# A change to a kernel

A Trainium2 kernel in Tile for eight cores. Each change is traced through the code before it is run; then its result is given, and at the end why.

## The inputs

From the reference program:

~~~python
kernel_name = 'mk_flamingo_gated_d1_seqx_r4_421739'
~~~

The reference program's inputs, by name, type and shape, before any split over the cores:

~~~text
x: bfloat16 [2, 1024, 256]
ctx_1024: bfloat16 [2, 77, 256]
fside_BxS2_0: bfloat16 [2, 77]
g_xattn: bfloat16 [1]
g_ffn: bfloat16 [1]
L0_xattn_Wq: bfloat16 [256, 1024]
L0_xattn_Wk: bfloat16 [256, 1024]
L0_xattn_Wv: bfloat16 [256, 1024]
L0_xattn_Wo: bfloat16 [1024, 256]
L0_ffn_wr: bfloat16 [256, 8]
L0_ffn_br: bfloat16 [8]
L0_ffn_w1: bfloat16 [8, 256, 1024]
L0_ffn_b1: bfloat16 [8, 1024]
L0_ffn_w2: bfloat16 [8, 1024, 256]
L0_ffn_b2: bfloat16 [8, 256]
~~~

## The kernel

This version passes the check below.

~~~python
import concourse.bass as bass
from concourse import mybir
from concourse.libnrt import CoreAddress, get_dma_mask_from_physical
from concourse.masks import make_identity
from concourse.replica_groups import logical_to_physical_core_id
F32 = mybir.dt.float32
BF = mybir.dt.bfloat16
I32 = mybir.dt.int32
F16 = mybir.dt.float16
U32 = mybir.dt.uint32
ALU = mybir.AluOpType
ACT = mybir.ActivationFunctionType
AX = mybir.AxisListType
EPS = 1e-5
def input_shard_spec():
    return {
        "x": ("core_a", ("core_b", "hbm"), None),
        "ctx_1024": ("core_a", None, None),
        "fside_BxS2_0": ("core_a", None),
    }
def kernel(tc, ins, outs):
    nc = tc.nc
    x = ins["x"][0]
    ctx = ins["ctx_1024"][0]
    S = 77
    with tc.sbuf_pool(name="sb", bufs=1) as sb, tc.psum_pool(name="ps", bufs=8) as ps, tc.manual_schedule():
        uid = [0]
        def T(shape, dt, name):
            return sb.tile(shape, dt, name=name)
        zz = T([128, 256], BF, "zz")
        def PB(dt=F32, warm=0):
            uid[0] += 1
            p = ps.tile([128, 512 if dt == F32 else 1024], dt, name=f"ps{uid[0]}", tag="ps")
            o = p[:].bitcast(F32) if dt == BF else p[:]
            for _ in range(warm):
                nc.tensor.matmul(o[:, 0:256], lhsT=zz[:, 0:128], rhs=zz[:], start=True, stop=True)
            return p
        def fill(n):
            PB(F32, n)
        xb = T([128, 2, 256], BF, "xb")
        cb = T([S, 256], BF, "cb")
        Wq = T([128, 2, 1024], BF, "Wq")
        Wk = T([128, 2, 1024], BF, "Wk")
        Wv = T([128, 2, 1024], BF, "Wv")
        Wo = T([128, 8, 256], BF, "Wo")
        W1 = T([128, 8, 2, 1024], BF, "W1")
        W2K = [(0, 6), (6, 8)]
        W2 = [T([128, 8, k1 - k0, 256], BF, f"W2{k0}") for k0, k1 in W2K]
        ind = T([S, 1], BF, "ind")
        wr = T([128, 2, 8], BF, "wr")
        br = T([128, 8], BF, "br")
        b1 = T([8, 1024], BF, "b1")
        b2 = T([8, 256], BF, "b2")
        gx = T([128, 2], BF, "gx")
        wkv = ins["L0_xattn_Wk"].rearrange("(k p) f -> p k f", p=128)
        wqv = ins["L0_xattn_Wq"].rearrange("(k p) f -> p k f", p=128)
        nc.sync.dma_start(out=xb[:], in_=x.rearrange("(t p) f -> p t f", p=128))
        nc.scalar.dma_start(out=Wk[:, :, 0:512], in_=wkv[:, :, 0:512])
        nc.sync.dma_start(out=cb[:], in_=ctx)
        nc.scalar.dma_start(out=Wq[:, :, 0:512], in_=wqv[:, :, 0:512])
        nc.sync.dma_start(out=Wk[:, :, 512:1024], in_=wkv[:, :, 512:1024])
        nc.sync.dma_start(out=Wq[:, :, 512:1024], in_=wqv[:, :, 512:1024])
        nc.scalar.preload_act_table(ACT.Exp)
        nc.sync.dma_start(out=ind[:], in_=ins["fside_BxS2_0"][0].rearrange("(p o) -> p o", o=1))
        nc.sync.dma_start(out=Wv[:], in_=ins["L0_xattn_Wv"].rearrange("(k p) f -> p k f", p=128))
        nc.sync.dma_start(out=wr[:], in_=ins["L0_ffn_wr"].rearrange("(k p) e -> p k e", p=128))
        nc.sync.dma_start(out=Wo[:], in_=ins["L0_xattn_Wo"].rearrange("(j p) f -> p j f", p=128))
        small = [
            (gx[:, 0:1], ins["g_xattn"][None, :].to_broadcast([128, 1])),
            (gx[:, 1:2], ins["g_ffn"][None, :].to_broadcast([128, 1])),
            (br[:], ins["L0_ffn_br"][None, :].to_broadcast([128, 8])),
            (b1[:], ins["L0_ffn_b1"][:, :]),
            (b2[:], ins["L0_ffn_b2"][:, :]),
        ]
        for e in range(8):
            nc.sync.dma_start(out=W1[:, e], in_=ins["L0_ffn_w1"][e].rearrange("(k p) f -> p k f", p=128))
            if e < len(small):
                nc.sync.dma_start(out=small[e][0], in_=small[e][1])
        for h, (k0, k1) in enumerate(W2K):
            for e in range(8):
                nc.sync.dma_start(out=W2[h][:, e], in_=ins["L0_ffn_w2"][e, k0 * 128:k1 * 128, :].rearrange("(k p) h -> p k h", p=128))
        nc.vector.memset(zz[:], 0.0)
        ident = T([128, 128], BF, "ident")
        make_identity(nc, ident[:])
        mhalf = T([128, 2], F32, "mhalf")
        nc.vector.memset(mhalf[:], -0.5)
        nmx = [T([128, 128], BF, f"nmx{i}") for i in range(2)]
        for t in nmx:
            nc.vector.memset(t[:], 0.0)
        vb = [T([S, 8, 65], BF, f"vb{n}") for n in range(2)]
        for t in vb:
            nc.vector.memset(t[:, :, 64:65], 1.0)
        ones = T([128, 128], BF, "ones")
        nc.vector.memset(ones[:], 1.0)
        sel = T([128, 8, S], BF, "sel")
        nc.vector.memset(sel[:], 0.0)
        E8 = T([8, 512], BF, "E8")
        nc.vector.memset(E8[:], 0.0)
        mv1 = [T([128, 2], F32, f"mv1{i}") for i in range(2)]
        st1 = [T([128, 6], F32, f"st1{i}") for i in range(2)]
        rs1 = [T([128, 1], F32, f"rs1{i}") for i in range(2)]
        ve1 = [T([128, 1], F32, f"ve1{i}") for i in range(2)]
        for i in range(2):
            nc.vector.bn_stats(out=st1[i][:], in_=xb[:, i])
            nc.vector.bn_aggr(out=mv1[i][:], in_=st1[i][:])
            nc.vector.tensor_scalar(out=ve1[i][:], in0=mv1[i][:, 1:2], scalar1=EPS, scalar2=None, op0=ALU.add)
            nc.gpsimd.tensor_tensor(out=rs1[i][:], in0=ve1[i][:], in1=mhalf[:, 0:1], op=ALU.pow)
        for s in range(2):
            v = sel[64 * s:64 * s + 64]
            nc.gpsimd.affine_select(out=v, in_=v, pattern=[[-1, 8], [0, S]], compare_op=ALU.not_equal, fill=1.0, base=0, channel_multiplier=1)
        triU = T([128, 128], BF, "triU")
        nc.gpsimd.memset(triU[:], 1.0)
        nc.gpsimd.affine_select(out=triU[:], in_=triU[:], pattern=[[1, 128]], compare_op=ALU.is_gt, fill=0.0, base=0, channel_multiplier=-1)
        iota = T([128, 8, 64], F16, "iota")
        nc.gpsimd.iota(iota[:], [[256, 8], [1, 64]], base=0, channel_multiplier=0, allow_small_or_imprecise_dtypes=True)
        iota8 = T([128, 8], F32, "iota8")
        nc.gpsimd.iota(iota8[:], [[1, 8]], base=0, channel_multiplier=0, allow_small_or_imprecise_dtypes=True)
        base = T([128, 2, 8], BF, "base")
        nc.gpsimd.iota(base[:], [[0, 2], [2, 8]], base=0, channel_multiplier=0, allow_small_or_imprecise_dtypes=True)
        e8v = E8[:].rearrange("p (e c) -> p e c", e=8)
        nc.gpsimd.affine_select(out=e8v, in_=e8v, pattern=[[-1, 8], [0, 64]], compare_op=ALU.not_equal, fill=1.0, base=0, channel_multiplier=1)
        iotaO = T([128, 2, 64], F16, "iotaO")
        nc.gpsimd.iota(iotaO[:], [[0, 2], [1, 64]], base=64, channel_multiplier=0, allow_small_or_imprecise_dtypes=True)
        pieces = [(i, h) for i in range(2) for h in range(2)]
        every = [T([64, 7, 256], BF, f"every{i}{h}") for i, h in pieces]
        thr = T([128, 3, 8], F32, "thr")
        nc.gpsimd.iota(thr[:], [[64, 3], [0, 8]], base=64, channel_multiplier=0, allow_small_or_imprecise_dtypes=True)
        identf = T([128, 128], F32, "identf")
        wrf = T([128, 2, 8], F32, "wrf")
        nc.gpsimd.tensor_copy(out=identf[:], in_=ident[:])
        nc.gpsimd.tensor_copy(out=wrf[:], in_=wr[:])
        for t in every[0:2]:
            nc.gpsimd.memset(t[:], 0.0)
        xn = [T([128, 256], BF, f"xn{i}") for i in range(2)]
        xnT = [T([128, 2, 128], BF, f"xnT{i}") for i in range(2)]
        cT = T([128, 2, S], BF, "cT")
        qT = {(i, a): T([128, 4, 128], BF, f"qT{i}{a}") for i in range(2) for a in range(2)}
        kT = [T([128, 4, S], BF, f"kT{b}") for b in range(2)]
        indf = T([S, 1], F32, "indf")
        tg = T([128, 2], F32, "tg")
        pc = PB(BF, 14)
        for k in range(2):
            nc.tensor.transpose(pc[:, k * 80:k * 80 + S], cb[:, k * 128:(k + 1) * 128], ident[0:S, 0:S])
        nc.scalar.copy(out=cT[:], in_=pc[:, 0:160].rearrange("p (k s) -> p k s", k=2)[:, :, 0:S])
        def ln1(i):
            nc.vector.tensor_scalar(out=xn[i][:], in0=xb[:, i], scalar1=mv1[i][:, 0:1], scalar2=rs1[i][:], op0=ALU.subtract, op1=ALU.mult)
            px = PB(BF)
            for k in range(2):
                nc.tensor.transpose(px[:, k * 128:k * 128 + 128], xn[i][:, k * 128:(k + 1) * 128], ident[:])
            nc.vector.tensor_copy(out=xnT[i][:], in_=px[:, 0:256].rearrange("p (k t) -> p k t", k=2))
        def kproj(b):
            p = PB()
            for j in range(4):
                for k in range(2):
                    nc.tensor.matmul(p[:, j * S:j * S + S], lhsT=Wk[:, k, (4 * b + j) * 128:(4 * b + j + 1) * 128], rhs=cT[:, k, :], start=(k == 0), stop=(k == 1))
            nc.scalar.copy(out=kT[b][:].rearrange("p j s -> p (j s)"), in_=p[:, 0:4 * S])
        def qproj(i, a):
            p = PB()
            for j in range(4):
                for k in range(2):
                    nc.tensor.matmul(p[:, j * 128:j * 128 + 128], lhsT=Wq[:, k, (4 * a + j) * 128:(4 * a + j + 1) * 128], rhs=xnT[i][:, k, :], start=(k == 0), stop=(k == 1))
            nc.scalar.copy(out=qT[i, a][:].rearrange("p j t -> p (j t)"), in_=p[:])
        pV = {}
        def vproj(n):
            pV[n] = PB()
            for k in range(2):
                nc.tensor.matmul(pV[n][0:S], lhsT=cT[:, k, :], rhs=Wv[:, k, n * 512:(n + 1) * 512], start=(k == 0), stop=(k == 1))
        def vout(n):
            nc.vector.tensor_scalar(out=vb[n][:, :, 0:64], in0=pV[n][0:S].rearrange("p (h d) -> p h d", d=64), scalar1=indf[:], scalar2=None, op0=ALU.mult)
        def q_of(i, a, jj, s):
            return qT[i, a][64 * s:64 * s + 64, jj, :]
        def k_of(a, jj, s):
            return kT[a][64 * s:64 * s + 64, jj, :]
        nmT = [T([128, 128], BF, f"nmT{i}") for i in range(2)]
        def rowmax(i, a, w=0):
            p = [PB(), PB(F32, w)]
            for jj in range(4):
                for s in range(2):
                    nc.tensor.matmul(p[s][:, jj * S:jj * S + S], lhsT=q_of(i, a, jj, s), rhs=k_of(a, jj, s), start=True, stop=True)
            for s in range(2):
                nc.vector.tensor_reduce(out=nmx[i][:, 64 * s + 4 * a:64 * s + 4 * a + 4], in_=p[s][:, 0:4 * S].rearrange("p (j s) -> p j s", s=S), axis=AX.X, op=ALU.max, negate=True)
        def nmt(i, w=0):
            pt = PB(BF, w)
            nc.tensor.transpose(pt[:, 0:128], nmx[i][:], ident[:])
            nc.scalar.copy(out=nmT[i][:], in_=pt[:, 0:128])
        pT = {(i, a, s): T([S, 4, 128], BF, f"pT{i}{a}{s}") for i in range(2) for a in range(2) for s in range(2)}
        psc = {}
        def score(i, a, w=0):
            psc[i, a] = p = [PB(), PB(F32, w)]
            for jj in range(4):
                for s in range(2):
                    nc.tensor.matmul(p[s][0:S, jj * 128:jj * 128 + 128], lhsT=k_of(a, jj, s), rhs=q_of(i, a, jj, s), start=(jj == 0), stop=False)
        def expo(i, a):
            p = psc[i, a]
            for jj in range(4):
                for s in range(2):
                    r = slice(64 * s, 64 * s + 64)
                    nc.tensor.matmul(p[s][0:S, jj * 128:jj * 128 + 128], lhsT=sel[r, 4 * a + jj, :], rhs=nmT[i][r, :], start=False, stop=(jj == 3))
            for s in range(2):
                nc.scalar.activation(pT[i, a, s][:].rearrange("p j t -> p (j t)"), p[s][0:S], ACT.Exp, scale=0.125)
        cx = {(i, a): T([128, 4, 2, 64], BF, f"cx{i}{a}") for i in range(2) for a in range(2)}
        rc = {(i, a, s): T([128, 4], F32, f"rc{i}{a}{s}") for i in range(2) for a in range(2) for s in range(2)}
        cxT = {(i, a): T([128, 4, 128], BF, f"cxT{i}{a}") for i in range(2) for a in range(2)}
        x2 = [T([128, 256], F32, f"x2{i}") for i in range(2)]
        def pv(i, a):
            p = [PB(), PB()]
            for s in range(2):
                for jj in range(4):
                    nc.tensor.matmul(p[s][:, jj * 65:jj * 65 + 65], lhsT=pT[i, a, s][:, jj, :], rhs=vb[a][:, 2 * jj + s, :], start=True, stop=True)
            v = [p[s][:, 0:260].rearrange("p (h d) -> p h d", d=65) for s in range(2)]
            for s in range(2):
                nc.vector.reciprocal(out=rc[i, a, s][:], in_=v[s][:, :, 64])
            for s in range(2):
                nc.vector.tensor_tensor(out=cx[i, a][:, :, s, :], in0=v[s][:, :, 0:64], in1=rc[i, a, s][:, :, None].to_broadcast([128, 4, 64]), op=ALU.mult)
        def cxt(i, a, halves=False):
            pt = PB(BF)
            for j in range(4):
                nc.tensor.transpose(pt[:, j * 128:(j + 1) * 128], cx[i, a][:, j].rearrange("p s d -> p (s d)"), ident[:])
            v = cxT[i, a][:].rearrange("p j t -> p (j t)")
            if halves:
                nc.scalar.copy(out=v[:, 0:256], in_=pt[:, 0:256])
                nc.vector.tensor_copy(out=v[:, 256:512], in_=pt[:, 256:512])
            else:
                nc.scalar.copy(out=v, in_=pt[:, 0:512])
        def pair(shape, dt, name):
            return [T(shape, dt, f"{name}{i}") for i in range(2)]
        mv, st, rs, ve = pair([128, 2], F32, "mv"), pair([128, 6], F32, "st"), pair([128, 1], F32, "rs"), pair([128, 1], F32, "ve")
        nmr, tsc, sc, m8 = pair([128, 1], F32, "nmr"), pair([128, 8], F32, "tsc"), pair([128, 8], F32, "sc"), pair([128, 8], F32, "m8")
        i8, oh, jk, code = pair([128, 8], U32, "i8"), pair([128, 8], BF, "oh"), pair([128, 8], F32, "jk"), pair([128, 1], F32, "code")
        xh, xl, xn2, P = pair([128, 256], BF, "xh"), pair([128, 256], BF, "xl"), pair([128, 256], BF, "xn2_"), pair([128, 512], BF, "P")
        x2T = pair([128, 2, 128], F32, "x2T")
        cs = T([128, 8], F32, "cs")
        pw, pu, pc2 = {}, {}, {}
        ohT = T([8, 256], BF, "ohT")
        b2g = T([8, 256], BF, "b2g")
        def wo(i, a):
            if a == 0:
                pw[i] = PB()
            for j in range(4):
                nc.tensor.matmul(pw[i][:, 0:256], lhsT=cxT[i, a][:, j], rhs=Wo[:, 4 * a + j, :], start=(a == 0 and j == 0), stop=(a == 1 and j == 3))
        def wo_out(i):
            nc.vector.scalar_tensor_tensor(out=x2[i][:], in0=pw[i][:, 0:256], scalar=tg[:, 0:1], in1=xb[:, i], op0=ALU.mult, op1=ALU.add)
        def ln2(i, step):
            if step == 0:
                nc.vector.bn_stats(out=st[i][:], in_=x2[i][:])
            elif step == 1:
                nc.vector.bn_aggr(out=mv[i][:], in_=st[i][:])
            else:
                nc.vector.tensor_scalar(out=ve[i][:], in0=mv[i][:, 1:2], scalar1=EPS, scalar2=None, op0=ALU.add)
                nc.gpsimd.tensor_tensor(out=rs[i][:], in0=ve[i][:], in1=mhalf[:, 0:1], op=ALU.pow)
        def route_t(i):
            pt = PB()
            for k in range(2):
                nc.tensor.transpose(pt[:, k * 128:(k + 1) * 128], x2[i][:, k * 128:(k + 1) * 128], identf[:])
            nc.scalar.copy(out=x2T[i][:].rearrange("p k t -> p (k t)"), in_=pt[:, 0:256])
        def route_u(i):
            pu[i] = u = PB()
            for k in range(2):
                nc.tensor.matmul(u[:, 0:8], lhsT=x2T[i][:, k], rhs=wrf[:, k, :], start=(k == 0), stop=(k == 1))
        def aff(i, step):
            if step == 0:
                nc.vector.tensor_scalar(out=nmr[i][:], in0=mv[i][:, 0:1], scalar1=rs[i][:], scalar2=-1.0, op0=ALU.mult, op1=ALU.mult)
            elif step == 1:
                nc.gpsimd.tensor_scalar(out=xn2[i][:], in0=x2[i][:], scalar1=rs[i][:], scalar2=nmr[i][:], op0=ALU.mult, op1=ALU.add)
            else:
                nc.vector.scalar_tensor_tensor(out=tsc[i][:], in0=cs[:], scalar=nmr[i][:], in1=br[:], op0=ALU.mult, op1=ALU.add)
        def pick(i, step):
            if step == 0:
                nc.vector.scalar_tensor_tensor(out=sc[i][:], in0=pu[i][:, 0:8], scalar=rs[i][:], in1=tsc[i][:], op0=ALU.mult, op1=ALU.add)
            elif step == 1:
                nc.vector.max(out=m8[i][:], in_=sc[i][:])
            elif step == 2:
                nc.vector.max_index(out=i8[i][:], in_max=m8[i][:], in_values=sc[i][:])
            else:
                nc.vector.tensor_scalar(out=oh[i][:], in0=iota8[:], scalar1=i8[i][:, 0:1], scalar2=None, op0=ALU.is_equal)
        def route_c(i):
            pc2[i] = c = PB()
            nc.tensor.matmul(c[:, 0:8], lhsT=ones[:], rhs=base[:, 0], start=True, stop=False)
            if i:
                nc.tensor.matmul(c[:, 0:8], lhsT=ones[:], rhs=oh[0][:], start=False, stop=False)
            nc.tensor.matmul(c[:, 0:8], lhsT=triU[:], rhs=oh[i][:], start=False, stop=True)
        def slot(i, step):
            if step == 0:
                nc.vector.scalar_tensor_tensor(out=jk[i][:], in0=pc2[i][:, 0:8], scalar=1.0, in1=oh[i][:], op0=ALU.mult, op1=ALU.mult, accum_out=code[i][:])
            else:
                nc.vector.tensor_scalar(out=P[i][:], in0=iota[:].rearrange("p e c -> p (e c)"), scalar1=code[i][:], scalar2=None, op0=ALU.is_equal)
        PT = pair([128, 4, 128], BF, "PT")
        def slot_t(i):
            pt = PB(BF)
            for g in range(4):
                nc.tensor.transpose(pt[:, g * 128:g * 128 + 128], P[i][:, g * 128:(g + 1) * 128], ident[:])
            nc.scalar.copy(out=PT[i][:].rearrange("p g t -> p (g t)"), in_=pt[:, 0:512])
        po = {}
        def residual_t():
            pt = PB(BF)
            for i in range(2):
                nc.tensor.transpose(pt[0:8, i * 128:(i + 1) * 128], oh[i][:], ident[:])
            nc.scalar.copy(out=ohT[:], in_=pt[0:8, 0:256])
        def split(i, step):
            if step == 0:
                nc.scalar.copy(out=xh[i][:], in_=x2[i][:])
            else:
                nc.gpsimd.tensor_tensor(out=xl[i][:], in0=x2[i][:], in1=xh[i][:], op=ALU.subtract)
        def residual(i, step):
            if step == 0:
                po[i] = PB()
                nc.tensor.matmul(po[i][:, 0:256], lhsT=ident[:], rhs=xh[i][:], start=True, stop=False)
            elif step == 1:
                nc.tensor.matmul(po[i][:, 0:256], lhsT=ident[:], rhs=xl[i][:], start=False, stop=False)
            else:
                if i == 0:
                    po[i] = PB()
                nc.tensor.matmul(po[i][:, 0:256], lhsT=ohT[:, i * 128:(i + 1) * 128], rhs=b2g[:], start=(i == 0), stop=False)
        fill(2)
        ln1(0)
        fill(1)
        kproj(0)
        qproj(0, 0)
        ln1(1)
        kproj(1)
        qproj(0, 1)
        rowmax(0, 0)
        qproj(1, 0)
        rowmax(0, 1)
        qproj(1, 1)
        nc.scalar.copy(out=indf[:], in_=ind[:])
        rowmax(1, 0)
        score(0, 0)
        nmt(0)
        rowmax(1, 1)
        expo(0, 0)
        score(0, 1)
        vproj(0)
        nmt(1)
        expo(0, 1)
        score(1, 0)
        vout(0)
        expo(1, 0)
        vproj(1)
        vout(1)
        pv(0, 0)
        nc.scalar.activation(tg[:], gx[:], ACT.Tanh)
        score(1, 1)
        expo(1, 1)
        pv(0, 1)
        cxt(0, 0)
        pv(1, 0)
        pv(1, 1)
        cxt(0, 1)
        wo(0, 0)
        wo(0, 1)
        cxt(1, 0)
        wo_out(0)
        cxt(1, 1, True)
        pcs = PB()
        for k in range(2):
            nc.tensor.matmul(pcs[:, 0:8], lhsT=ones[:], rhs=wr[:, k, :], start=(k == 0), stop=(k == 1))
        wo(1, 0)
        b1T = T([128, 8, 8], F32, "b1T")
        pb = PB(BF)
        for f in range(8):
            nc.tensor.transpose(pb[:, 8 * f:8 * f + 8], b1[:, f * 128:(f + 1) * 128], ident[0:8, 0:8])
        wo(1, 1)
        route_t(0)
        nc.scalar.copy(out=b1T[:].rearrange("p f e -> p (f e)"), in_=pb[:, 0:64])
        ln2(0, 0)
        nc.vector.tensor_copy(out=cs[:], in_=pcs[:, 0:8])
        ln2(0, 1)
        ln2(0, 2)
        wo_out(1)
        ln2(1, 0)
        aff(0, 0)
        ln2(1, 1)
        ln2(1, 2)
        aff(0, 2)
        aff(0, 1)
        fill(4)
        route_t(1)
        route_u(0)
        route_u(1)
        nc.scalar.preload_act_table(ACT.Gelu)
        pick(0, 0)
        pick(0, 1)
        pick(0, 2)
        pick(0, 3)
        fill(3)
        split(1, 0)
        route_c(0)
        aff(1, 0)
        aff(1, 1)
        split(1, 1)
        aff(1, 2)
        pick(1, 0)
        pick(1, 1)
        slot(0, 0)
        pick(1, 2)
        pick(1, 3)
        slot(0, 1)
        residual(1, 0)
        fill(3)
        route_c(1)
        pg = [PB(), PB()]
        for k in range(2):
            nc.tensor.matmul(pg[k][:], lhsT=xn2[0][:, k * 128:(k + 1) * 128], rhs=P[0][:], start=True, stop=False)
        pn = PB()
        for i in range(2):
            nc.tensor.matmul(pn[:, 0:8], lhsT=ones[:], rhs=oh[i][:], start=(i == 0), stop=(i == 1))
        slot(1, 0)
        slot(1, 1)
        v24 = T([128, 3, 8], F32, "v24")
        cm = T([128, 8], F32, "cm")
        ce = T([128, 8], U32, "ce")
        more = T([128, 1], I32, "more")
        nc.vector.tensor_tensor(out=v24[:], in0=pn[:, None, 0:8].to_broadcast([128, 3, 8]), in1=thr[:], op=ALU.subtract)
        nc.vector.max(out=cm[:], in_=v24[:].rearrange("p j e -> p (j e)"))
        nc.vector.max_index(out=ce[:], in_max=cm[:], in_values=v24[:].rearrange("p j e -> p (j e)"))
        nc.vector.tensor_scalar(out=more[:], in0=cm[:, 1:2], scalar1=0.0, scalar2=None, op0=ALU.is_gt)
        residual_t()
        xsT = [[T([128, 256], BF, f"xsT{k}{h}") for h in range(2)] for k in range(2)]
        for k in range(2):
            nc.tensor.matmul(pg[k][:], lhsT=xn2[1][:, k * 128:(k + 1) * 128], rhs=P[1][:], start=False, stop=True)
        for h in range(2):
            nc.scalar.copy(out=xsT[0][h][:], in_=pg[0][:, h * 256:h * 256 + 256])
            nc.vector.tensor_copy(out=xsT[1][h][:], in_=pg[1][:, h * 256:h * 256 + 256])
        nc.vector.tensor_scalar(out=b2g[:], in0=b2[:], scalar1=tg[0:8, 1:2], scalar2=None, op0=ALU.mult)
        slot_t(0)
        residual(1, 1)
        class Block:
            def __init__(self, n, bank=None):
                self.n, self.bank = n, bank
                self.ef, self.oe = T([128, 1], F32, f"ef{n}"), T([128, 8], F32, f"oe{n}")
                self.c, self.P = pair([128, 1], F32, f"c{n}_"), pair([128, 128], BF, f"P{n}_")
                self.b = [T([128, 8, 8 >> m], F32, f"b{n}{m}") for m in range(4)]
                self.xs = T([128, 2, 64], BF, f"xs{n}")
                self.PT = T([128, 2, 128], BF, f"PT{n}_")
                self.h, self.hp = T([128, 8, 64], BF, f"h{n}"), T([128, 8, 64], F32, f"hp{n}")
                self.W1 = T([128, 2, 1024], BF, f"W1{n}")
                self.W2 = [T([128, k1 - k0, 256], BF, f"W2{n}{k0}") for k0, k1 in W2K]
                self.y = T([128, 256], BF, f"y{n}")
            def find(self, eng):
                eng.tensor_copy(out=self.ef[:], in_=ce[:, self.n:self.n + 1])
                self.e = ce
                sh = self.ef
                if self.n:
                    j, e, sh = (T([128, 1], F32, f"{v}{self.n}") for v in ("j", "e", "sh"))
                    g = T([128, 1], F32, f"g{self.n}")
                    self.e = T([128, 8], U32, f"eu{self.n}")
                    eng.tensor_scalar(out=g[:], in0=self.ef[:], scalar1=8.0, scalar2=None, op0=ALU.is_ge)
                    eng.tensor_scalar(out=j[:], in0=self.ef[:], scalar1=16.0, scalar2=g[:], op0=ALU.is_ge, op1=ALU.add)
                    eng.tensor_scalar(out=g[:], in0=j[:], scalar1=-8.0, scalar2=self.ef[:], op0=ALU.mult, op1=ALU.add)
                    eng.tensor_copy(out=self.ef[:], in_=g[:])
                    eng.tensor_copy(out=self.e[:, self.n:self.n + 1], in_=g[:])
                    eng.tensor_scalar(out=sh[:], in0=j[:], scalar1=0.25, scalar2=g[:], op0=ALU.mult, op1=ALU.add)
                for i in range(2):
                    eng.tensor_scalar(out=self.c[i][:], in0=sh[:], scalar1=-256.0, scalar2=code[i][:], op0=ALU.mult, op1=ALU.add)
                    eng.tensor_scalar(out=self.P[i][:], in0=iotaO[:].rearrange("p s c -> p (s c)"), scalar1=self.c[i][:], scalar2=None, op0=ALU.is_equal)
                eng.tensor_scalar(out=self.oe[:], in0=iota8[:], scalar1=self.ef[:], scalar2=None, op0=ALU.is_equal)
                eng.tensor_tensor(out=self.b[0][:], in0=b1T[:], in1=self.oe[:, None, :].to_broadcast([128, 8, 8]), op=ALU.mult)
                for n in range(3):
                    m = 4 >> n
                    eng.tensor_tensor(out=self.b[n + 1][:], in0=self.b[n][:, :, 0:m], in1=self.b[n][:, :, m:2 * m], op=ALU.add)
            def psum(self, dt=F32):
                if self.bank is None:
                    return PB(dt)
                return self.bank if dt == F32 else self.bank[:].bitcast(dt)
            def gather(self):
                p = self.psum()
                for k in range(2):
                    for i in range(2):
                        nc.tensor.matmul(p[:, 64 * k:64 * k + 64], lhsT=xn2[i][:, k * 128:(k + 1) * 128], rhs=self.P[i][:, 0:64], start=(k == 0 and i == 0), stop=(k == 1 and i == 1))
                nc.scalar.copy(out=self.xs[:].rearrange("p k c -> p (k c)"), in_=p[:, 0:128])
                pt = self.psum(BF)
                for i in range(2):
                    nc.tensor.transpose(pt[:, 128 * i:128 * i + 128], self.P[i][:], ident[:])
                nc.scalar.copy(out=self.PT[:].rearrange("p k c -> p (k c)"), in_=pt[:, 0:256])
            def copy_w1(self):
                self.ev = nc.vector.value_load(self.e[0:1, self.n:self.n + 1], min_val=0, max_val=7)
                nc.vector.tensor_copy(out=self.W1[:], in_=W1[:, bass.ds(self.ev, 1)].rearrange("p o k f -> p (o k) f"))
            def copy_w2(self, h):
                nc.vector.tensor_copy(out=self.W2[h][:], in_=W2[h][:, bass.ds(self.ev, 1)].rearrange("p o k h -> p (o k) h"))
            def w1(self):
                p = self.psum()
                for f in range(8):
                    for k in range(2):
                        nc.tensor.matmul(p[:, 64 * f:64 * f + 64], lhsT=self.W1[:, k, f * 128:(f + 1) * 128], rhs=self.xs[:, k], start=(f == 0 and k == 0), stop=(f == 7 and k == 1))
                nc.vector.tensor_tensor(out=self.hp[:], in0=p[:].rearrange("p (e c) -> p e c", e=8), in1=self.b[3][:].to_broadcast([128, 8, 64]), op=ALU.add)
                nc.scalar.activation(self.h[:], self.hp[:], ACT.Gelu)
            def w2(self, half):
                if half == 0:
                    self.py = self.psum()
                k0, k1 = W2K[half]
                for k in range(k0, k1, 2):
                    for s in range(2):
                        nc.tensor.matmul(self.py[64 * s:64 * s + 64, 0:256], lhsT=self.h[:, k + s], rhs=self.W2[half][:, k + s - k0], start=(k == 0), stop=(k == 6))
                if half:
                    nc.scalar.activation(self.y[:], self.py[:, 0:256], ACT.Copy, scale=tg[:, 1:2])
            def back(self):
                back([self.PT[:, i] for i in range(2)], self.y)
        blk = Block(0)
        blk.find(nc.gpsimd)
        for t in every[2:4]:
            nc.gpsimd.memset(t[:], 0.0)
        hT = [T([128, 512], BF, f"hT{f}") for f in range(8)]
        hp = [T([128, 512], F32, f"hp{f}") for f in range(8)]
        for f in range(8):
            p = PB()
            for e in range(8):
                for k in range(2):
                    nc.tensor.matmul(p[:, 64 * e:64 * e + 64], lhsT=W1[:, e, k, f * 128:(f + 1) * 128], rhs=xsT[k][e // 4][:, 64 * (e % 4):64 * (e % 4) + 64], start=(e == 0 and k == 0), stop=(e == 7 and k == 1))
            if f == 4:
                blk.gather()
            nc.vector.tensor_tensor(out=hp[f][:].rearrange("p (e c) -> p e c", e=8), in0=p[:].rearrange("p (e c) -> p e c", e=8), in1=b1T[:, f, :, None].to_broadcast([128, 8, 64]), op=ALU.add)
            nc.scalar.activation(hT[f][:], hp[f][:], ACT.Gelu)
            if f == 3:
                blk.copy_w1()
            if f == 0:
                for i in range(2):
                    residual(i, 2)
            if f == 1:
                slot_t(1)
        blk.w1()
        blk.copy_w2(0)
        yb = [T([128, 256], BF, f"yb{g}") for g in range(4)]
        py = [PB() for g in range(4)]
        def w2(k, g):
            for s in range(2):
                nc.tensor.matmul(py[g][64 * s:64 * s + 64, 0:256], lhsT=hT[k][:, g * 128 + 64 * s:g * 128 + 64 * s + 64], rhs=W2[k // 6][:, 2 * g + s, k % 6], start=(k == 0), stop=(k == 7))
        fo = [T([128, 256], BF, f"fo{i}") for i in range(2)]
        def back(pt, y, last=False):
            for i in range(2):
                for s in range(2):
                    nc.tensor.matmul(po[i][64 * s:64 * s + 64, 0:256], lhsT=pt[i][:, 64 * s:64 * s + 64], rhs=y[:], start=False, stop=last)
        def slots(g):
            back([PT[i][:, g] for i in range(2)], yb[g], last=(g == 3))
        for g in range(4):
            for k in range(6):
                w2(k, g)
        blk.w2(0)
        for g in range(4):
            for k in range(6, 8):
                w2(k, g)
            if g == 1:
                blk.copy_w2(1)
            if g % 2:
                nc.vector.tensor_scalar(out=yb[g][:], in0=py[g][:, 0:256], scalar1=tg[:, 1:2], scalar2=None, op0=ALU.mult)
            else:
                nc.scalar.activation(yb[g][:], py[g][:, 0:256], ACT.Copy, scale=tg[:, 1:2])
            if g > 1:
                slots(g - 2)
            if g == 2:
                blk.w2(1)
        slots(2)
        blk.back()
        with tc.If(nc.values_load(more[0:1, 0:1], engines=[mybir.EngineType.PE, mybir.EngineType.DVE, mybir.EngineType.Activation]) > 0, preferred_fallthrough_block=False):
            bank = PB()
            for n in (1, 2):
                rare = Block(n, bank)
                rare.find(nc.vector)
                rare.gather()
                rare.copy_w1()
                rare.w1()
                for half in range(2):
                    rare.copy_w2(half)
                    rare.w2(half)
                rare.back()
        slots(3)
        nc.vector.tensor_tensor(out=fo[0][:], in0=po[0][:, 0:256], in1=x2[0][:], op=ALU.add)
        nc.scalar.copy(out=fo[1][:], in_=po[1][:, 0:256])
        rows = outs[0][:, :, :].flatten_outer_dims()
        ov = rows.rearrange("(r t p) f -> p r t f", p=128, t=2)
        oh4 = rows.rearrange("(r t h p) f -> h p r t f", p=64, t=2, h=2)
        with tc.collective(replica_groups=[list(range(8))], shared_outs=[t[:] for t in every], sems=4) as cc:
            for arm in tc.SwitchCoreId([mybir.EngineType.Pool], n=128):
                rank = arm.logical % 8
                first = logical_to_physical_core_id(arm.logical - rank)
                if rank:
                    to = CoreAddress.from_physical(first)
                    mask = get_dma_mask_from_physical(arm.pa.phys, first)
                    for n, (i, h) in enumerate(pieces):
                        cc.remote_dma(every[n][:, rank - 1], fo[i][64 * h:64 * h + 64, :], remote_sem=cc.sems[n], pid=to.pnc, routing_id=to.rid, dma_engine_mask=mask)
                else:
                    total = sum(bin(get_dma_mask_from_physical(logical_to_physical_core_id(arm.logical + r), arm.pa.phys)).count("1") for r in range(1, 8))
                    cc.wait_entry_barrier(synchronizes=[t[:] for t in every])
                    for n in range(4):
                        cc.wait_inc(cc.sems[n], total, acquire=[every[n][:]])
        for i in range(2):
            nc.scalar.dma_start(out=ov[:, 0, i], in_=fo[i][:])
        for n, (i, h) in enumerate(pieces):
            nc.sync.dma_start(out=oh4[h, :, 1:8, i], in_=every[n][:])
~~~

## The check

Each version is built for the chip and then run in the instruction-level simulator with its race detector on. The run must end, and the outputs must be finite and agree with the reference within bounds. A version can fail by a data race, a semaphore race, a deadlock, NaN or inf, wrong values, a read of memory that it has not written, or a refusal by the build. The simulator fills memory that was never written with NaN and refuses most reads of bytes that still belong to an earlier tile. Tile gives a tile its slot at its first write; tiles of one tag take their slots in the order in which the code first writes them, while other ready work may be reordered; a deadlock over slots is found when the kernel is built.

## Change 1, to the kernel above

~~~diff
--- before.py
+++ after.py
@@ -224,12 +224,12 @@
                 nc.scalar.copy(out=v, in_=pt[:, 0:512])
         def pair(shape, dt, name):
             return [T(shape, dt, f"{name}{i}") for i in range(2)]
-        mv, st, rs, ve = pair([128, 2], F32, "mv"), pair([128, 6], F32, "st"), pair([128, 1], F32, "rs"), pair([128, 1], F32, "ve")
-        nmr, tsc, sc, m8 = pair([128, 1], F32, "nmr"), pair([128, 8], F32, "tsc"), pair([128, 8], F32, "sc"), pair([128, 8], F32, "m8")
+        mv, st, rs = pair([128, 2], F32, "mv"), pair([128, 6], F32, "st"), pair([128, 1], F32, "rs")
+        ctr, sc, m8 = pair([128, 8], F32, "ctr"), pair([128, 8], F32, "sc"), pair([128, 8], F32, "m8")
         i8, oh, jk, code = pair([128, 8], U32, "i8"), pair([128, 8], BF, "oh"), pair([128, 8], F32, "jk"), pair([128, 1], F32, "code")
         xh, xl, xn2, P = pair([128, 256], BF, "xh"), pair([128, 256], BF, "xl"), pair([128, 256], BF, "xn2_"), pair([128, 512], BF, "P")
         x2T = pair([128, 2, 128], F32, "x2T")
-        cs = T([128, 8], F32, "cs")
+        ncs = T([128, 8], F32, "ncs")
         pw, pu, pc2 = {}, {}, {}
         ohT = T([8, 256], BF, "ohT")
         b2g = T([8, 256], BF, "b2g")
@@ -243,11 +243,9 @@
         def ln2(i, step):
             if step == 0:
                 nc.vector.bn_stats(out=st[i][:], in_=x2[i][:])
-            elif step == 1:
+            else:
                 nc.vector.bn_aggr(out=mv[i][:], in_=st[i][:])
-            else:
-                nc.vector.tensor_scalar(out=ve[i][:], in0=mv[i][:, 1:2], scalar1=EPS, scalar2=None, op0=ALU.add)
-                nc.gpsimd.tensor_tensor(out=rs[i][:], in0=ve[i][:], in1=mhalf[:, 0:1], op=ALU.pow)
+                nc.gpsimd.tensor_scalar(out=rs[i][:], in0=mv[i][:, 1:2], scalar1=EPS, scalar2=-0.5, op0=ALU.add, op1=ALU.pow)
         def route_t(i):
             pt = PB()
             for k in range(2):
@@ -257,19 +255,16 @@
             pu[i] = u = PB()
             for k in range(2):
                 nc.tensor.matmul(u[:, 0:8], lhsT=x2T[i][:, k], rhs=wrf[:, k, :], start=(k == 0), stop=(k == 1))
-        def aff(i, step):
-            if step == 0:
-                nc.vector.tensor_scalar(out=nmr[i][:], in0=mv[i][:, 0:1], scalar1=rs[i][:], scalar2=-1.0, op0=ALU.mult, op1=ALU.mult)
-            elif step == 1:
-                nc.gpsimd.tensor_scalar(out=xn2[i][:], in0=x2[i][:], scalar1=rs[i][:], scalar2=nmr[i][:], op0=ALU.mult, op1=ALU.add)
-            else:
-                nc.vector.scalar_tensor_tensor(out=tsc[i][:], in0=cs[:], scalar=nmr[i][:], in1=br[:], op0=ALU.mult, op1=ALU.add)
+        def xnorm(i):
+            nc.gpsimd.tensor_scalar(out=xn2[i][:], in0=x2[i][:], scalar1=mv[i][:, 0:1], scalar2=rs[i][:], op0=ALU.subtract, op1=ALU.mult)
         def pick(i, step):
             if step == 0:
-                nc.vector.scalar_tensor_tensor(out=sc[i][:], in0=pu[i][:, 0:8], scalar=rs[i][:], in1=tsc[i][:], op0=ALU.mult, op1=ALU.add)
+                nc.vector.scalar_tensor_tensor(out=ctr[i][:], in0=ncs[:], scalar=mv[i][:, 0:1], in1=pu[i][:, 0:8], op0=ALU.mult, op1=ALU.add)
             elif step == 1:
+                nc.vector.scalar_tensor_tensor(out=sc[i][:], in0=ctr[i][:], scalar=rs[i][:], in1=br[:], op0=ALU.mult, op1=ALU.add)
+            elif step == 2:
                 nc.vector.max(out=m8[i][:], in_=sc[i][:])
-            elif step == 2:
+            elif step == 3:
                 nc.vector.max_index(out=i8[i][:], in_max=m8[i][:], in_values=sc[i][:])
             else:
                 nc.vector.tensor_scalar(out=oh[i][:], in0=iota8[:], scalar1=i8[i][:, 0:1], scalar2=None, op0=ALU.is_equal)
@@ -328,16 +323,16 @@
         score(0, 0)
         nmt(0)
         rowmax(1, 1)
+        vproj(0)
         expo(0, 0)
         score(0, 1)
-        vproj(0)
+        vproj(1)
         nmt(1)
         expo(0, 1)
         score(1, 0)
         vout(0)
+        vout(1)
         expo(1, 0)
-        vproj(1)
-        vout(1)
         pv(0, 0)
         nc.scalar.activation(tg[:], gx[:], ACT.Tanh)
         score(1, 1)
@@ -345,13 +340,13 @@
         pv(0, 1)
         cxt(0, 0)
         pv(1, 0)
+        cxt(0, 1)
         pv(1, 1)
-        cxt(0, 1)
         wo(0, 0)
+        cxt(1, 0)
         wo(0, 1)
-        cxt(1, 0)
+        cxt(1, 1, True)
         wo_out(0)
-        cxt(1, 1, True)
         pcs = PB()
         for k in range(2):
             nc.tensor.matmul(pcs[:, 0:8], lhsT=ones[:], rhs=wr[:, k, :], start=(k == 0), stop=(k == 1))
@@ -364,37 +359,33 @@
         route_t(0)
         nc.scalar.copy(out=b1T[:].rearrange("p f e -> p (f e)"), in_=pb[:, 0:64])
         ln2(0, 0)
-        nc.vector.tensor_copy(out=cs[:], in_=pcs[:, 0:8])
+        nc.vector.tensor_scalar(out=ncs[:], in0=pcs[:, 0:8], scalar1=-1.0, scalar2=None, op0=ALU.mult)
         ln2(0, 1)
-        ln2(0, 2)
         wo_out(1)
         ln2(1, 0)
-        aff(0, 0)
         ln2(1, 1)
-        ln2(1, 2)
-        aff(0, 2)
-        aff(0, 1)
+        xnorm(0)
         fill(4)
+        route_u(0)
         route_t(1)
-        route_u(0)
         route_u(1)
         nc.scalar.preload_act_table(ACT.Gelu)
         pick(0, 0)
         pick(0, 1)
         pick(0, 2)
         pick(0, 3)
+        pick(0, 4)
         fill(3)
         split(1, 0)
         route_c(0)
-        aff(1, 0)
-        aff(1, 1)
-        split(1, 1)
-        aff(1, 2)
         pick(1, 0)
         pick(1, 1)
+        xnorm(1)
+        split(1, 1)
+        pick(1, 2)
         slot(0, 0)
-        pick(1, 2)
         pick(1, 3)
+        pick(1, 4)
         slot(0, 1)
         residual(1, 0)
         fill(3)
~~~

### Trace

**Step 1. The diff, hunk by hunk.**
- Declarations: `ve`, `nmr`, `tsc` and `cs` go. `ctr` (pair, [128, 8] F32) and `ncs` ([128, 8] F32) come in.
- `ln2`: two steps instead of three. `rs[i]` is now one Pool `tensor_scalar` reading `mv[i][:, 1:2]`.
- `aff` is replaced by `xnorm`, a Pool `tensor_scalar` from `x2`, `mv` and `rs` into `xn2`.
- `pick`: five steps. Step 0 reads PSUM `pu[i]` into `ctr`, step 1 writes `sc`, and steps 2 to 4 are the old 1 to 3.
- Attention order: `vproj(0)`, `vproj(1)` and `vout(1)` move earlier (PSUM tag `ps`, banks `pV[n]`).
- Context order: `cxt(0, 1)` before `pv(1, 1)`; `cxt(1, 0)` before `wo(0, 1)`; `cxt(1, 1, True)` before `wo_out(0)`.
- Router order: `ncs` from `pcs`, `route_u(0)` before `route_t(1)`, new `pick` and `xnorm` calls.

**Step 2. Does any removed name survive?** The users of `nmr` and `tsc` were `aff` and old `pick` step 0; `cs` was used in `aff` and the evacuation of `pcs`; `ve` only in `ln2`. All are rewritten. `ve1` and `mhalf` remain for the first layer norm, which still reads `mhalf[:, 0:1]`. No `aff(` or `ln2(i, 2)` call is left. Block's tiles are named `c0_0`, `ef0` and so on, distinct from `ctr0` and `ncs`. Every new name has a declaration.

**Step 3. Step numbers of `pick`.** For tile 0 the calls are 0, 1, 2, 3, 4 in a row. For tile 1 they are 0, 1, then 2, then 3 and 4 after `slot(0, 0)`. Step 3 is `max_index` and the `else` at 4 writes `oh`. A call list ending at 3 would leave `oh` unwritten, but both lists reach 4 before `route_c(0)` and `route_c(1)` respectively. `ln2(0, 1)` and `ln2(1, 1)` both fall into the `else`, so `mv` and `rs` are written for both tiles.

**Step 4. Is the arithmetic the same?** Old: sc = u·rs + (cs·(−mean·rs) + br). New: ctr = ncs·mean + u with ncs = −cs, then sc = ctr·rs + br, which gives rs·(u − mean·cs) + br. These are equal algebraically, with F32 intermediates. The `scalar_tensor_tensor` order is (in0 op0 scalar) op1 in1: `ncs` times `mv[:, 0:1]`, plus `pu`; then `ctr` times `rs`, plus `br`. The sign sits in `scalar1=-1.0` on `pcs`. For `xn2`, (x2 − mean)·rs replaces x2·rs − mean·rs. For `rs`, (var + 1e-5)^−0.5 matches the old pair. Only fp32 rounding differs, which could flip an argmax solely at a near tie.

**Step 5. Are the operands legal?** `ctr` takes in0 from SBUF and in1 from PSUM; the Trainium skill's PSUM page says a VectorE instruction may take at most one tensor input from PSUM, and there is exactly one. The scalar `mv[i][:, 0:1]` is F32 [128, 1]. The second instruction has SBUF inputs `ctr` and `br`, both starting at partition 0, so the two-quadrant hang condition is not met. `xnorm` has two F32 pointer scalars and no PSUM operand. The new `rs` reads `mv`, which is SBUF, so Pool may read it. Is `pow` allowed as op1 of a Pool `tensor_scalar` with an immediate −0.5? The kernel already runs `ALU.pow` on Pool in `tensor_tensor` and runs two-op `tensor_scalar` on Pool in `aff`; the combination itself the Trainium skill does not say. This remains a small residue.

**Step 6. First reads across engines.** `mv[0]` is written by DVE `bn_aggr`; Pool reads it for `rs[0]`, and DVE reads it again in `pick(0, 0)`. `rs[0]` goes Pool to Pool in `xnorm(0)` and Pool to DVE in `pick(0, 1)`. These are whole-tile dependencies on declared tiles, and Tile generates the semaphores for them. The Pool hazard between Q7 cores concerns partitions written by a different core; `rs[p]` and its reader are on the same partition p. Pool order is rs0, rs1, `xnorm(0)`, `xnorm(1)`, `split(1, 1)`. rs1 waits on `bn_aggr` of tile 1, which waits on `wo_out(1)` and hence PE's `wo(1, 1)`; none of those waits on `xnorm(0)`. No loop.

**Step 7. PSUM slots around the V projection.** Eight banks; name tiles in first-write order: psc00 (y, z), nmt0 a, rowmax(1,1) b c, pV0 d, psc01 e f, pV1 g, nmt1 h, psc10 i j, pv00 k l, psc11 m n, pv01 o p. On a rotation, g takes y, released by Exp(0,0). Its PE matmuls in `expo(0, 0)` precede `vproj(1)` and need only `nmT[0]`, so that closes. Tile h takes z likewise. Tiles i and j take a and b: the nmt0 copy on ACT and a rowmax reduce on DVE, both earlier. Tile l takes d, freed by `vout(0)`; o takes g, freed by `vout(1)`. Both are on DVE ahead of `pv(0, 0)`'s reciprocals. Taken as a free count instead, pV0, pV1, psc01 (2), nmt1 and psc10 (2) come to seven banks. `vout` needs `indf`, which ACT copies before `rowmax(1, 0)`.

**Step 8. Could ACT or PE wait in a circle there?** ACT order: nmt0 copy, Exp(0,0), nmt1 copy, Exp(0,1), Exp(1,0). The nmt1 copy needs `nmx[1]`, written by DVE reduces that precede `vout(0)`. `expo(1, 0)` on PE comes after the `nmt(1)` transpose. Each wait points backwards in program order.

**Step 9. The context and output projections.** PE: `cxt(0,1)`, `pv(1,1)`, `wo(0,0)`, `cxt(1,0)`, `wo(0,1)`, `cxt(1,1)`. `cxT[0, 1]` is written by the `cxt(0, 1)` copy before `wo(0, 1)` reads it. `cx[0, 1]` comes from `pv(0, 1)`, earlier. The group in `pw[0]` is open across the `cxt(1, 0)` transposes; a transpose clears bits in its own bank, and `pt` is a separate live tile, so the partial sum keeps its bits. DVE now copies half of `cxt(1, 1)` before `wo_out(0)`. That copy needs `cx[1, 1]`, already made on DVE by `pv(1, 1)`, so it cannot wait for `wo_out(0)`. With pw0, two cxt banks, pcs and pw1 the group stays well under eight.

**Step 10. Router banks.** Sequence: pcs 0, pw1 1, pb 2, rt0 3, fill 4, pu0 5, rt1 6, pu1 7, fill 8, c0 9, po1 10, fill 11, c1 12, pg 13 and 14, pn 15. Slot by slot, on a rotation: 8 waits for `ncs`, which DVE executes before `wo_out(1)`; 9 for `wo_out(1)`; 10 for the `b1T` copy. On the same rotation, tile 13 waits for `pick(0, 0)`, 14 for the rt1 copy, 15 for `pick(1, 0)`. All these readers come earlier, and their inputs are written before the waiting matmul. `route_u(0)` needs `x2T[0]` from ACT's copy in `route_t(0)` and `wrf`; both precede it. `pick(1, 0)` reads `pu[1]` after `route_u(1)`.

**Step 11. Late order.** `xnorm(0)` precedes the `pg` matmuls on `xn2[0]`; `xnorm(1)` precedes those on `xn2[1]`. `split(1, 0)` on ACT writes `xh[1]` before Pool's `split(1, 1)`. The SBUF total falls, since six small tiles and `cs` leave for two and `ncs`.

**Step 12. Weighing.** No fault was followed to a failure. The riskiest new access is `pick(i, 0)` reading `pu[i][:, 0:8]` with `mv` and `ncs`; it is closed by `route_u(i)` and the `ncs` line standing ahead of it, with a single PSUM input. The residue is the Pool `add`/`pow` form in `ln2`, a possible build refusal, and behind it a near-tie routing change. The forecast is that the version passes.

Verdict before the run: it passes the check (chance of passing: 88 in 100).

### Result

The version was refused by the build.

~~~text
AssertionError: tensor_scalar on nc.gpsimd: op0=add and op1=pow must each be one of bypass, add, subtract, mult, max, min, is_equal, is_gt, is_ge, is_le, is_lt, the Pool engine's TENSOR_SCALAR op set (neuron-cc: NCC_IXCG966 "Instruction engine check failed (Pool)"; a bit-vector op pair is a Vector-engine-only form there, NCC_IBIR766). not_equal and the bit-vector ops run on nc.vector.tensor_scalar; divide, pow, mod and abs_max on neither engine's tensor_scalar
~~~

## Trying a fix

Steps 5 and 12 left this open as their residue: the Pool line in `ln2` that writes `rs[i]` with `op0=ALU.add, op1=ALU.pow`. The message refuses `op1=pow`; `add` is in its list. `pow` has to stay in `tensor_tensor` with `mhalf`, after a Pool `add`; `xnorm` uses only listed ops.

~~~diff
--- before.py
+++ after.py
@@ -246,5 +246,6 @@
             else:
                 nc.vector.bn_aggr(out=mv[i][:], in_=st[i][:])
-                nc.gpsimd.tensor_scalar(out=rs[i][:], in0=mv[i][:, 1:2], scalar1=EPS, scalar2=-0.5, op0=ALU.add, op1=ALU.pow)
+                nc.gpsimd.tensor_scalar(out=rs[i][:], in0=mv[i][:, 1:2], scalar1=EPS, scalar2=None, op0=ALU.add)
+                nc.gpsimd.tensor_tensor(out=rs[i][:], in0=rs[i][:], in1=mhalf[:, 0:1], op=ALU.pow)
         def route_t(i):
             pt = PB()
~~~

`add` alone is in the message's list, and the first layer norm already runs `pow` in a Pool `tensor_tensor` with `mhalf`. The second instruction overwrites `rs[i]` element for element, on the same partitions, so no other core's data is read. No tile is added. `xnorm` and `pick` follow both writes. What remains is a fault that the refusal hid, in the moved banks or a near tie in the routing; the recount of the eight banks closes. Chance of passing: 90 in 100.

The patched version passed the check.

The run confirms that the Pool `add`, followed by `pow` in `tensor_tensor`, builds and passes with the rest of the change; it was not run on a chip. For the check this cures the fault, since the refused form is gone. It gives up only the single instruction for `rs[i]`: each tile now takes two on Pool, still without `ve`. The moved projections and the new `pick` order passed together, not one by one.

## Why change 1 failed

The rule that decides the case comes from the build's message: the op set belongs to the instruction form on its engine, and `pow` is on neither engine's `tensor_scalar`, so moving the fused line to `nc.vector` would be refused too. Before the change `ln2` kept within it: a Vector `tensor_scalar` added `EPS`, and a Pool `tensor_tensor` took the power against `mhalf`.

On a chip. The build refuses this version, so no program exists and nothing reaches a chip.

The trace in hindsight. Step 5 went wrong. It asked about this very instruction, then rested on "The kernel already runs `ALU.pow` on Pool in `tensor_tensor` and runs two-op `tensor_scalar` on Pool in `aff`". An op legal in one instruction form need not be legal in another on the same engine. Step 12 called the rest a residue and still ranked the PSUM read in `pick(i, 0)` as the riskiest access.

The printed code held a warning. The passing kernel takes this power for `rs1` and for `rs`. Both times it spends a separate `ve1` or `ve` tile, a constant tile `mhalf` and a `tensor_tensor`, although Pool's two-op `tensor_scalar` stood in `aff`. That detour suggests the restriction without proving it.

Step 10 says that tiles 8 and 9 wait for `ncs` and `wo_out(1)`, which fits its rotation. The patched version keeps that order and those tiles and passed, so nothing there was a second fault.

To carry over. When two instructions (here a Vector add and a Pool power) are fused into one Pool `tensor_scalar`, check each op against that instruction's own op set; `pow` accepted in a Pool `tensor_tensor` says nothing about `tensor_scalar`, where the builder refuses it on both Pool and Vector.
